# A change to a kernel

A Trainium2 kernel in raw Bass. Each change is traced through the code before it is run; then its result is given, and at the end why.

## The inputs

From the reference program:

~~~python
kernel_name = 'mk_flamingo_gated_d2_seqx_r4_70f2af'
~~~

The reference program's inputs, by name, type and shape:

~~~text
x: float32 [4, 512, 256]
ctx_1024: float32 [4, 64, 256]
mask_1x1xSxS2_ik0: int32 [1, 1, 512, 64]
g_xattn: float32 [2]
g_ffn: float32 [2]
L0_xattn_Wq: float32 [256, 256]
L0_xattn_Wk: float32 [256, 256]
L0_xattn_Wv: float32 [256, 256]
L0_xattn_Wo: float32 [256, 256]
L0_ffn_Wr: float32 [256, 8]
L0_ffn_br: float32 [8]
L0_ffn_W1: float32 [8, 256, 1024]
L0_ffn_b1: float32 [8, 1024]
L0_ffn_W2: float32 [8, 1024, 512]
L0_ffn_b2: float32 [8, 512]
L0_ffn_W3: float32 [8, 512, 256]
L0_ffn_b3: float32 [8, 256]
L1_xattn_Wq_w: float32 [256, 256]
L1_xattn_Wq_b: float32 [256]
L1_xattn_Wk_w: float32 [256, 256]
L1_xattn_Wk_b: float32 [256]
L1_xattn_Wv_w: float32 [256, 256]
L1_xattn_Wv_b: float32 [256]
L1_xattn_Wo_w: float32 [256, 256]
L1_xattn_Wo_b: float32 [256]
L1_ffn_gate_w: float32 [2, 256]
L1_ffn_w1: float32 [2, 256, 1024]
L1_ffn_b1: float32 [2, 1024]
L1_ffn_w2: float32 [2, 1024, 256]
L1_ffn_b2: float32 [2, 256]
L1_ffn_sw1: float32 [256, 1024]
L1_ffn_sb1: float32 [1024]
L1_ffn_sw2: float32 [1024, 256]
L1_ffn_sb2: float32 [256]
~~~

## The kernel

This version passes the check below. Parts that the changes do not touch are left out, as marked.

~~~python
import numpy as np
from contextlib import ExitStack
import concourse.bass as bass
from concourse import mybir
F32 = mybir.dt.float32
F32R = mybir.dt.float32r
BF16 = mybir.dt.bfloat16
I32 = mybir.dt.int32
ALU = mybir.AluOpType
ACT = mybir.ActivationFunctionType
AX = mybir.AxisListType
B, S, D = 4, 512, 256
KEYS = 64
HEADS = 16
HD = D // HEADS
P = 128
T = B * S
NT = T // P
TB = S // P
C = D // P
PAIRS = HEADS // 2
HPC = HEADS // C
E0, F1, F2 = 8, 1024, 512
E1, FH = 2, 1024
M1, M2, MH = F1 // P, F2 // P, FH // P
SLOT = 256
HALVES = SLOT // P
SLOTS0 = T // SLOT + E0 - 1
SLOTS1 = T // SLOT + E1 - 1
EPS = 1e-5
MASKED = -1e9 * HD ** 0.5
SCALE = HD ** -0.5
RSQRT_SEED = 0x5F3759DF
VIS = 16
META = 32
def f32(ap):
    return ap.bitcast(F32)
def mm3(nc, out, wh, wl, xh, xl, start, stop):
    nc.tensor.matmul(out, wh, xh, start=start, stop=False)
    nc.tensor.matmul(out, wh, xl, start=False, stop=False)
    return nc.tensor.matmul(out, wl, xh, start=False, stop=stop)
# ... lines 42 to 57 left out
def attention_phase(nc, k, L, io):
    soft = L == 1
    E = E1 if soft else E0
    ctx = ExitStack()
    with ctx:
        def sb(name, shape, dt=F32):
            return ctx.enter_context(nc.sbuf_tensor(f"{name}_{L}", shape, dt))
        def sem(name):
            return ctx.enter_context(nc.semaphore(f"{name}_{L}"))
# ... lines 67 to 111 left out
        s_done, p_ok, pv_done, oh_ok, ol_ok = (sem(n) for n in ("s_done", "p_ok", "pv_done", "oh_ok", "ol_ok"))
        y_done, y_used, lg_done, lg_ok = (sem(n) for n in ("y_done", "y_used", "lg_done", "lg_ok"))
        xr_ok, vz0 = sem("xr_ok"), sem("vz0")
        if soft:
# ... lines 116 to 118 left out
        WQ, WK, WV, WO = range(4)
        ps = k["ps"]
        STEPS = B + 2
        CLD = 16 * (6 if soft else 2)
        block = ctx.enter_context(nc.Block())
        @block.sync
        def _(sp):
            if not soft:
                for b in range(B):
                    sp.dma_start(k["x"][:, b * TB:(b + 1) * TB, :], io["x"][b]).then_inc(x_ld[b], 16)
                    if b == 0:
                        sp.dma_start(k["ctx_raw"][:], io["ctx"]).then_inc(ctx_ld, 16)
                        sp.dma_start(w_raw[:], io["wa"][L]).then_inc(w_ld, 16)
                sp.dma_start(k["g_raw"][:], io["g"]).then_inc(g_ld, 16)
                sp.dma_start(br[:], io["br"]).then_inc(c_ld, 16)
                sp.dma_start(rw[:], io["rw"][L]).then_inc(c_ld, 16)
                sp.wait_ge(z_ok, 1)
                nz = 0
                for scratch in ("xs0", "ys0", "xs1", "ys1"):
                    rows = k[scratch].shape[0]
                    for a in range(0, rows, 1024):
                        n = min(1024, rows - a)
                        sp.dma_start(k[scratch][a:a + n, :].rearrange("(p r) d -> p (r d)", p=P),
                                     k["zeros"][:, 0:n // P * D]).then_inc(z_st, 16)
                        nz += 16
                sp.wait_ge(z_st, nz)
            else:
                sp.dma_start(w_raw[:], io["wa"][L]).then_inc(w_ld, 16)
                for dst, src in ((bq, "bq"), (bk, "bk"), (bv, "bv"), (bo, "bo"), (mask_i, "mask")):
                    sp.dma_start(dst[:], io[src]).then_inc(c_ld, 16)
                sp.dma_start(rw[:], io["rw"][L]).then_inc(c_ld, 16)
        @block.gpsimd
        def _(pool):
            if not soft:
                nc.gpsimd.memset(k["ident"][:], 0.0).then_inc(i_ok, 1)
                nc.gpsimd.memset(k["head_rows"][:], 1.0).then_inc(i_ok, 1)
                nc.gpsimd.memset(k["below"][:], 1.0).then_inc(i_ok, 1)
                pool.wait_ge(i_ok, 3)
                nc.gpsimd.affine_select(out=k["ident"][:], in_=k["ident"][:], compare_op=ALU.not_equal, fill=1.0,
                                        base=0, pattern=[[-1, P]], channel_multiplier=1).then_inc(i_ok, 1)
                nc.gpsimd.affine_select(out=k["head_rows"][:], in_=k["head_rows"][:], compare_op=ALU.is_ge, fill=0.0,
                                        base=0, pattern=[[-HD, HPC]], channel_multiplier=1).then_inc(i_ok, 1)
                pool.wait_ge(i_ok, 5)
                nc.gpsimd.affine_select(out=k["head_rows"][:], in_=k["head_rows"][:], compare_op=ALU.is_ge, fill=0.0,
                                        base=HD - 1, pattern=[[HD, HPC]], channel_multiplier=-1).then_inc(mk_ok, 1)
                nc.gpsimd.affine_select(out=k["below"][:], in_=k["below"][:], compare_op=ALU.is_gt, fill=0.0,
                                        base=0, pattern=[[1, P]], channel_multiplier=-1).then_inc(mk_ok, 1)
                nc.gpsimd.memset(k["zeros"][:], 0.0).then_inc(z_ok, 1)
                nc.gpsimd.memset(k["ones_b"][:], 1.0).then_inc(mk_ok, 1)
                nc.gpsimd.memset(k["den_w"][:], 0.0).then_inc(mk_ok, 1)
                pool.wait_ge(mk_ok, 4)
                nc.gpsimd.memset(k["den_w"][0:KEYS, 0:HD], 1.0).then_inc(mk_ok, 1)
                pool.wait_ge(mk_ok, 5)
                nc.gpsimd.memset(k["den_w"][KEYS:P, HD:2 * HD], 1.0).then_inc(mk_ok, 1)
                pool.wait_ge(mk_ok, 6)
            nc.gpsimd.memset(vz[:], 0.0).then_inc(vz0, 1)
            if soft:
                for n in range(NT):
                    if n == 0:
                        pool.wait_ge(fill_ok, 1)
                    pool.wait_ge(s_used, 2 * n + 1)
                    nc.gpsimd.tensor_tensor(sc[:, n % 2], sc[:, n % 2],
                                            fill[:, n % TB, None, :].to_broadcast([P, HEADS, KEYS]), ALU.add).then_inc(sm_ok, 1)
        @block.scalar
        def _(act):
            def to_hi(dst, src, done, waits):
                for s_, v_ in waits:
                    act.wait_ge(s_, v_)
                nc.scalar.activation(dst, src, ACT.Copy).then_inc(done, 1)
            if not soft:
                to_hi(k["ctx_hi"][:], k["ctx_raw"][:, :, :, None, :].to_broadcast([P, C, B, 2, KEYS]), ctxh_ok, [(ctx_ld, 16)])
            to_hi(w_hi[:], w_raw[:], wh_ok, [(w_ld, 16)])
            if not soft:
# ... lines 192 to 210 left out
            def transposed_hi(dst):
                trn[0] += 1
                act.wait_ge(tr_done, trn[0])
                nc.scalar.activation(dst, ps[:, 0:2, :], ACT.Copy).then_inc(th_ok, 1)
            def attend(b):
                for j in range(PAIRS):
                    n = b * PAIRS + j
                    act.wait_ge(s_done, n + 1)
                    if n >= 3:
                        act.wait_ge(pv_done, n - 2)
                    nc.scalar.activation(prob[:, n % 3, :], ps[:, 4 + n % 2, :], ACT.Sigmoid, scale=SCALE).then_inc(p_ok, 1)
# ... lines 222 to 258 left out
        def _(dve):
            chain = [0]
            def link(ins):
                chain[0] += 1
                ins.then_inc(dve_chain, 1)
                dve.wait_ge(dve_chain, chain[0])
# ... lines 265 to 290 left out
            def transposed_lo(b):
                dve.wait_ge(th_ok, thn[0])
                nc.vector.tensor_tensor(k["xT_lo"][:, :, b * S:(b + 1) * S], ps[:, 0:2, :],
                                        f32(k["xT_hi"][:, :, b * S:(b + 1) * S]), ALU.subtract).then_inc(tl_ok, 1)
            def attend(b):
                for c in range(C):
                    dve.wait_ge(pv_done, b * PAIRS + (c + 1) * PAIRS // C)
                    if b >= 2 and c == 0:
                        dve.wait_ge(y_done, TB * (b - 1))
                    link(nc.vector.tensor_copy(oT_hi[:, b % 2, c], ps[:, 6 + c, :]))
                    nc.vector.tensor_tensor(oT_lo[:, b % 2, c], ps[:, 6 + c, :], f32(oT_hi[:, b % 2, c]), ALU.subtract).then_inc(ol_ok, 1)
            def attend_soft(b):
                def second_half(n, i):
                    dve.wait_ge(pt_done, n + 1)
                    nc.vector.tensor_copy(pT[:, 4:8, i * P:(i + 1) * P], ps[:, 5, :].rearrange("p (j q) -> p j q", j=4)).then_inc(pt_ok, 1)
# ... lines 306 to 320 left out
                for c in range(C):
                    link(nc.vector.reciprocal(den_r[:], ps[:, 4 + c, :]))
                    link(nc.vector.tensor_tensor(oN[:], ps[:, 6 + c, :], den_r[:], ALU.mult))
                    if b >= 2 and c == 0:
                        dve.wait_ge(y_done, TB * (b - 1))
                    link(nc.vector.tensor_copy(oT_hi[:, b % 2, c], oN[:]))
                    last = nc.vector.tensor_tensor(oT_lo[:, b % 2, c], oN[:], f32(oT_hi[:, b % 2, c]), ALU.subtract)
                last.then_inc(ol_ok, 1)
            def back(b):
                for i in range(TB):
                    n = b * TB + i
                    dve.wait_ge(y_done, n + 1)
                    if n == 0 and not soft:
                        dve.wait_ge(tg_ok, 1)
                    if soft:
                        nc.vector.tensor_tensor(yb[:], ps[:, 2 + n % 2, 0:D], bo[:], ALU.add).then_inc(y_used, 1)
                        dve.wait_ge(y_used, n + 1)
                        link(nc.vector.scalar_tensor_tensor(out=k["x"][:, n, :], in0=yb[:], scalar=k["tg"][:, L:L + 1],
                                                            in1=k["x"][:, n, :], op0=ALU.mult, op1=ALU.add))
                    else:
                        nc.vector.scalar_tensor_tensor(out=k["x"][:, n, :], in0=ps[:, 2 + n % 2, 0:D], scalar=k["tg"][:, L:L + 1],
                                                       in1=k["x"][:, n, :], op0=ALU.mult, op1=ALU.add).then_inc(y_used, 1)
                dve.wait_ge(y_used, (b + 1) * TB)
                normalise(range(b * TB, (b + 1) * TB), lambda i, t: k["xn"][:, t, :], xn_ok)
                if soft:
                    thn[0] += 1
# ... lines 347 to 354 left out
            if not soft:
                dve.wait_ge(ctxh_ok, 1)
                nc.vector.tensor_tensor(k["ctx_lo"][:].rearrange("p c b t n -> p (c b) t n"),
                                        k["ctx_raw"][:].rearrange("p c b n -> p (c b) n")[:, :, None, :].to_broadcast([P, C * B, 2, KEYS]),
                                        f32(k["ctx_hi"][:].rearrange("p c b t n -> p (c b) t n")), ALU.subtract).then_inc(ctxl_ok, 1)
            dve.wait_ge(wh_ok, 1)
            nc.vector.tensor_tensor(w_lo[:], w_raw[:], f32(w_hi[:]), ALU.subtract).then_inc(wl_ok, 1)
# ... lines 362 to 397 left out
        def _(pe):
# ... lines 399 to 474 left out
            def back(b):
                pe.wait_ge(ol_ok, (1 if soft else C) * (b + 1))
                pe.wait_ge(ql_ok, min(b + 3, B))
                for i in range(TB):
                    n = b * TB + i
                    if n >= 2:
                        pe.wait_ge(y_used, n - 1)
                    if i == 0 and b:
                        pe.wait_ge(lg_ok, b)
                    for c in range(C):
                        t = slice(i * P, (i + 1) * P)
                        last = mm3(nc, ps[:, 2 + n % 2, 0:D], oT_hi[:, b % 2, c, t], oT_lo[:, b % 2, c, t],
                                   w_hi[:, WO, c, :], w_lo[:, WO, c, :], c == 0, c == C - 1)
                    last.then_inc(y_done, 1)
                eight_transposes(lambda i, c: k["xn"][:, b * TB + i, c * P:(c + 1) * P], tn[0] + 1)
                if not soft:
                    tn[1] += 1
# ... lines 492 to 507 left out
            for m in range(C):
                for c in range(C):
                    w = slice(m * P, (m + 1) * P)
                    last = mm3(nc, ps[:, 4 + m, 0:B * KEYS], w_hi[:, WK, c, w], w_lo[:, WK, c, w],
                               k["ctx_hi"][:, c, :, 0, :], k["ctx_lo"][:, c, :, 0, :], c == 0, c == C - 1)
            last.then_inc(kp_done, 1)
            for b in range(B):
                if b >= 2:
                    pe.wait_ge(vz_ok, b - 1)
                for c in range(C):
                    last = mm3(nc, ps[:, 6 + b % 2, 0:D], k["ctx_hi"][:, c, b].rearrange("p t n -> p (t n)"),
                               k["ctx_lo"][:, c, b].rearrange("p t n -> p (t n)"), w_hi[:, WV, c, :], w_lo[:, WV, c, :], c == 0, c == C - 1)
                last.then_inc(vp_done, 1)
# ... lines 521 to 540 left out
def routing_phase(nc, k, L):
    E = E1 if L else E0
    lg, pos, meta, xs = (k[f"{n}{L}"] for n in ("lg", "pos", "meta", "xs"))
    ctx = ExitStack()
    with ctx:
        def sb(name, shape, dt=F32):
            return ctx.enter_context(nc.sbuf_tensor(f"r_{name}_{L}", shape, dt))
        def sem(name):
            return ctx.enter_context(nc.semaphore(f"r_{name}_{L}"))
# ... lines 550 to 558 left out
        over = sb("over", [P, E, T // SLOT])
# ... lines 560 to 571 left out
        def _(pool):
            for e in range(E):
                nc.gpsimd.memset(rank[:, e:e + 1], float(E - e)).then_inc(consts, 1)
            for j in range(T // SLOT):
                nc.gpsimd.memset(step[:, j:j + 1], float(j * SLOT)).then_inc(consts, 1)
            nc.gpsimd.memset(ones[:], 1.0).then_inc(consts, 1)
            nc.gpsimd.memset(ends[:, 0:1], 0.0).then_inc(consts, 1)
            nc.gpsimd.memset(seen[:, 0:1], 0.0).then_inc(consts, 1)
            nc.gpsimd.memset(meta[:], 0).then_inc(consts, 1)
            nc.gpsimd.memset(inside[:], 1.0).then_inc(consts, 1)
            pool.wait_ge(consts, E + T // SLOT + 5)
            nc.gpsimd.memset(inside[:, :, 0:1], 0.0).then_inc(consts, 1)
            pool.wait_ge(pos_ok, 1)
            for t in range(NT):
                pool.indirect_dma_start(out=xs, out_offset=bass.IndirectOffsetOnAxis(ap=pos[:, t:t + 1], axis=0),
                                        in_=k["xn"][:, t, :], in_offset=None).then_inc(scat, 16)
            pool.wait_ge(scat, 16 * NT)
        @block.scalar
        def _(act):
            if L:
                act.wait_ge(exp_in, 1)
                nc.scalar.activation(eq[:], eq[:], ACT.Exp).then_inc(exp_ok, 1)
        @block.vector
        def _(dve):
            chain = [0]
            def link(ins):
                chain[0] += 1
                ins.then_inc(chain_s, 1)
                dve.wait_ge(chain_s, chain[0])
            def first_best(src):
                link(nc.vector.tensor_reduce(top[:], src, AX.X, ALU.max))
                link(nc.vector.tensor_tensor(eq[:], src, top[:, :, None].to_broadcast([P, NT, E]), ALU.is_ge))
                link(nc.vector.tensor_tensor(eq[:], eq[:], rank[:, None, :].to_broadcast([P, NT, E]), ALU.mult))
                link(nc.vector.tensor_reduce(top[:], eq[:], AX.X, ALU.max))
                link(nc.vector.tensor_tensor(oh[:], eq[:], top[:, :, None].to_broadcast([P, NT, E]), ALU.is_ge))
            dve.wait_ge(consts, E + T // SLOT + 6)
            if L:
                link(nc.vector.tensor_reduce(top[:], lg[:], AX.X, ALU.max))
                nc.vector.tensor_tensor(eq[:], lg[:], top[:, :, None].to_broadcast([P, NT, E]), ALU.subtract).then_inc(exp_in, 1)
                dve.wait_ge(exp_ok, 1)
                link(nc.vector.tensor_copy(lg[:], eq[:]))
            first_best(lg[:])
            nc.vector.tensor_copy(oh_b[:], oh[:]).then_inc(oh_ok, 1)
            dve.wait_ge(pre_ok, 1)
            link(nc.vector.tensor_copy(tot[:], ps[:, 1, 0:NT * E].rearrange("p (t e) -> p e t", e=E)))
            link(nc.vector.tensor_tensor_scan(upto[:].rearrange("p e t -> p (e t)"), inside[:].rearrange("p e t -> p (e t)"),
                                              tot[:].rearrange("p e t -> p (e t)"), 0.0, ALU.mult, ALU.add))
            link(nc.vector.tensor_tensor(over[:], upto[:, :, NT - 1:NT].to_broadcast([P, E, T // SLOT]),
                                         step[:, None, :].to_broadcast([P, E, T // SLOT]), ALU.is_gt))
            link(nc.vector.tensor_reduce(slots[:], over[:], AX.X, ALU.add))
            link(nc.vector.tensor_scalar(some[:], slots[:], 0.0, None, ALU.is_gt))
            link(nc.vector.tensor_tensor_scan(ends[:, 1:E + 1], ones[:], slots[:], 0.0, ALU.mult, ALU.add))
            link(nc.vector.tensor_tensor_scan(seen[:, 1:E + 1], ones[:], some[:], 0.0, ALU.mult, ALU.add))
            link(nc.vector.tensor_copy(meta[0:1, 0:E + 1], ends[0:1, :]))
            link(nc.vector.tensor_copy(meta[0:1, VIS:VIS + E + 1], seen[0:1, :]))
            link(nc.vector.tensor_tensor(tot[:], upto[:], tot[:], ALU.subtract))
            link(nc.vector.tensor_scalar(slots[:], ends[:, 0:E], float(SLOT), None, ALU.mult))
            link(nc.vector.tensor_tensor(tot[:], tot[:], slots[:, :, None].to_broadcast([P, E, NT]), ALU.add))
            link(nc.vector.tensor_tensor(place[:], ps[:, 0, 0:NT * E].rearrange("p (t e) -> p t e", e=E),
                                         tot[:].rearrange("p e t -> p t e"), ALU.add))
            link(nc.vector.tensor_tensor(place[:], place[:], oh[:], ALU.mult))
            link(nc.vector.tensor_reduce(posf[:], place[:], AX.X, ALU.add))
            nc.vector.tensor_copy(pos[:], posf[:]).then_inc(pos_ok, 1)
        @block.tensor
        def _(pe):
            pe.wait_ge(oh_ok, 1)
            rows = oh_b[:].rearrange("p t e -> p (t e)")
            nc.tensor.matmul(ps[:, 0, 0:NT * E], k["below"][:], rows, start=True, stop=True)
            nc.tensor.matmul(ps[:, 1, 0:NT * E], k["ones_b"][:], rows, start=True, stop=True).then_inc(pre_ok, 1)
def slots_of(eng, meta, e, most):
    n0 = eng.value_load(meta[0:1, bass.ds(e, 1)], min_val=0, max_val=most - 1)
    n1 = eng.value_load(meta[0:1, bass.ds(e + 1, 1)], min_val=0, max_val=most)
    v = eng.value_load(meta[0:1, bass.ds(e + VIS, 1)], min_val=0, max_val=E0)
    return n0, n1, v
def experts_phase(nc, k, io):
    BL = M1 + M2
    ctx = ExitStack()
    with ctx:
        def sb(name, shape, dt=F32):
            return ctx.enter_context(nc.sbuf_tensor(f"e_{name}", shape, dt))
        def sem(name):
            return ctx.enter_context(nc.semaphore(f"e_{name}"))
        w1_raw, w2_raw, w3_raw = sb("w1_raw", [P, C, F1]), sb("w2_raw", [P, M1, F2]), sb("w3_raw", [P, M2, D])
        w1_hi, w2_hi, w3_hi = sb("w1_hi", [P, C, F1], F32R), sb("w2_hi", [P, M1, F2], F32R), sb("w3_hi", [P, M2, D], F32R)
        w1_lo, w2_lo, w3_lo = sb("w1_lo", [P, C, F1], F32R), sb("w2_lo", [P, M1, F2], F32R), sb("w3_lo", [P, M2, D], F32R)
        b1, b2, b3 = sb("b1", [P, E0 * M1]), sb("b2", [P, E0 * M2]), sb("b3", [P, E0 * D])
        xg = sb("xg", [P, HALVES, D])
        gT_hi, gT_lo = sb("gT_hi", [P, C, SLOT], F32R), sb("gT_lo", [P, C, SLOT], F32R)
        h32 = sb("h32", [P, 2, SLOT])
        h_hi, h_lo = sb("h_hi", [P, BL, SLOT], F32R), sb("h_lo", [P, BL, SLOT], F32R)
        yo = sb("yo", [P, HALVES, D])
        tick, tick_ok = sb("tick", [P, 3]), sem("tick_ok")
        b_ld, w1_ld, w2_ld, w3_ld, xg_ld, y_st = (sem(n) for n in ("b_ld", "w1_ld", "w2_ld", "w3_ld", "xg_ld", "y_st"))
        w1h_ok, w1l_ok, w2h_ok, w2l_ok, w3h_ok, w3l_ok = (sem(n) for n in ("w1h_ok", "w1l_ok", "w2h_ok", "w2l_ok", "w3h_ok", "w3l_ok"))
        gt_done, gh_ok, gl_ok, hb_done = (sem(n) for n in ("gt_done", "gh_ok", "gl_ok", "hb_done"))
        gelu_ok, hh_ok, hl_ok, y_done, y_used = (sem(n) for n in ("gelu_ok", "hh_ok", "hl_ok", "y_done", "y_used"))
        ps, meta, xs, ys = k["ps"], k["meta0"], k["xs0"], k["ys0"]
        xs_v = xs.rearrange("(s t p) d -> s p t d", p=P, t=HALVES)
        block = ctx.enter_context(nc.Block())
        @block.sync
        def _(sp):
            for dst, src in ((b1, "b1"), (b2, "b2"), (b3, "b3")):
                sp.dma_start(dst[:], io[src]).then_inc(b_ld, 16)
            with sp.Fori(0, E0) as e:
                n0, n1, v = slots_of(sp, meta, e, SLOTS0)
                with sp.If(n0 < n1):
                    sp.wait_ge(w1l_ok, v)
                    sp.dma_start(w1_raw[:], io["W1"][bass.ds(e * P, P)]).then_inc(w1_ld, 16)
                    sp.wait_ge(w2l_ok, v * M1)
                    sp.dma_start(w2_raw[:], io["W2"][bass.ds(e * P, P)]).then_inc(w2_ld, 16)
                    sp.wait_ge(w3l_ok, v)
                    sp.dma_start(w3_raw[:], io["W3"][bass.ds(e * P, P)]).then_inc(w3_ld, 16)
                sp.end_ifs()
        @block.gpsimd
        def _(pool):
            def slot(s, v=None, n0=None):
                pool.wait_ge(gt_done, s + 1)
                pool.dma_start(xg[:], xs[bass.ds((s + 1) * SLOT, SLOT), :].rearrange("(t p) d -> p t d", p=P)).then_inc(xg_ld, 16)
                if v is not None:
                    pool.wait_ge(w2_ld, 16 * v + 16)
                    pool.wait_ge(hb_done, n0 * BL)
                    nc.gpsimd.tensor_tensor(tick[:, 1:2], tick[:, 0:1], tick[:, 0:1], ALU.add)
                    for m in range(M1):
                        nc.gpsimd.tensor_copy(w2_hi[:, m], w2_raw[:, m]).then_inc(w2h_ok, 1)
                    pool.wait_ge(w3_ld, 16 * v + 16)
                    pool.wait_ge(y_done, n0 * HALVES)
                    nc.gpsimd.tensor_tensor(tick[:, 2:3], tick[:, 0:1], tick[:, 0:1], ALU.add)
                    nc.gpsimd.tensor_copy(w3_hi[:], w3_raw[:]).then_inc(w3h_ok, 1)
                pool.wait_ge(y_used, HALVES * s + HALVES + 1)
                pool.dma_start(ys[bass.ds(s * SLOT, SLOT), :].rearrange("(t p) d -> p t d", p=P), yo[:]).then_inc(y_st, 16)
            nc.gpsimd.memset(tick[:], 0.0).then_inc(tick_ok, 1)
            pool.wait_ge(tick_ok, 1)
            pool.dma_start(xg[:], xs[0:SLOT, :].rearrange("(t p) d -> p t d", p=P)).then_inc(xg_ld, 16)
            with pool.Fori(0, E0) as e:
                n0, n1, v = slots_of(pool, meta, e, SLOTS0)
                with pool.If(n0 < n1):
                    slot(n0, v, n0)
                    with pool.If(n0 + 1 < n1):
                        with pool.Fori(n0 + 1, n1) as s:
                            slot(s)
                    pool.end_ifs()
                pool.end_ifs()
            pool.wait_ge(y_st, n1 * 16)
        @block.scalar
        def _(act):
            def slot(s, e):
                for m in range(BL):
                    act.wait_ge(hb_done, s * BL + m + 1)
                    act.wait_ge(hl_ok, s * BL + m)
                    bias = b1[:, bass.ds(e * M1 + m, 1)] if m < M1 else b2[:, bass.ds(e * M2 + m - M1, 1)]
                    nc.scalar.activation(h32[:, m % 2], ps[:, 2 + m % 2, 0:SLOT], ACT.Gelu, bias=bias).then_inc(gelu_ok, 1)
                    if m == M1 - 1:
                        transposed(s + 1)
            def transposed(s):
                act.wait_ge(gt_done, s + 1)
                nc.scalar.activation(gT_hi[:], ps[:, 0, :].rearrange("p (c n) -> p c n", c=C), ACT.Copy).then_inc(gh_ok, 1)
            act.sem_inc(gelu_ok, 2)
            transposed(0)
            act.wait_ge(b_ld, 48)
            with act.Fori(0, E0) as e:
                n0, n1, v = slots_of(act, meta, e, SLOTS0)
                with act.If(n0 < n1):
                    act.wait_ge(w1_ld, 16 * v + 16)
                    act.wait_ge(hb_done, n0 * BL)
                    nc.scalar.activation(w1_hi[:], w1_raw[:], ACT.Copy).then_inc(w1h_ok, 1)
                    with act.Fori(n0, n1) as s:
                        slot(s, e)
                act.end_ifs()
        @block.vector
        def _(dve):
            def transposed(s):
                dve.wait_ge(gh_ok, s + 1)
                nc.vector.tensor_tensor(gT_lo[:], ps[:, 0, :].rearrange("p (c n) -> p c n", c=C), f32(gT_hi[:]),
                                        ALU.subtract).then_inc(gl_ok, 1)
            def slot(s, e, v=None):
                for m in range(BL):
                    n = s * BL + m
                    dve.wait_ge(gelu_ok, n + 3)
                    nc.vector.tensor_copy(h_hi[:, m], h32[:, m % 2]).then_inc(hh_ok, 1)
                    dve.wait_ge(hh_ok, n + 1)
                    nc.vector.tensor_tensor(h_lo[:, m], h32[:, m % 2], f32(h_hi[:, m]), ALU.subtract).then_inc(hl_ok, 1)
                    if v is not None and m < M1:
                        dve.wait_ge(w2h_ok, v * M1 + m + 1)
                        nc.vector.tensor_tensor(w2_lo[:, m], w2_raw[:, m], f32(w2_hi[:, m]), ALU.subtract).then_inc(w2l_ok, 1)
                    if m == M1 - 1:
                        transposed(s + 1)
                if v is not None:
                    dve.wait_ge(w3h_ok, v + 1)
                    nc.vector.tensor_tensor(w3_lo[:], w3_raw[:], f32(w3_hi[:]), ALU.subtract).then_inc(w3l_ok, 1)
                dve.wait_ge(y_st, 16 * s)
                for t in range(HALVES):
                    dve.wait_ge(y_done, HALVES * s + t + 1)
                    nc.vector.tensor_tensor(yo[:, t], ps[:, 4 + t, 0:D], b3[:, bass.ds(e * D, D)], ALU.add).then_inc(y_used, 1)
            dve.sem_inc(hl_ok, 1)
            dve.sem_inc(y_used, 1)
            transposed(0)
            dve.wait_ge(b_ld, 48)
            with dve.Fori(0, E0) as e:
                n0, n1, v = slots_of(dve, meta, e, SLOTS0)
                with dve.If(n0 < n1):
                    dve.wait_ge(w1h_ok, v + 1)
                    nc.vector.tensor_tensor(w1_lo[:], w1_raw[:], f32(w1_hi[:]), ALU.subtract).then_inc(w1l_ok, 1)
                    slot(n0, e, v)
                    with dve.If(n0 + 1 < n1):
                        with dve.Fori(n0 + 1, n1) as s:
                            slot(s, e)
                    dve.end_ifs()
                dve.end_ifs()
        @block.tensor
        def _(pe):
            def transpose_slot(s):
                pe.wait_ge(xg_ld, 16 * s + 16)
                for c in range(C):
                    for t in range(HALVES):
                        last = nc.tensor.transpose(ps[:, 0, c * SLOT + t * P:c * SLOT + (t + 1) * P],
                                                   xg[:, t, c * P:(c + 1) * P], k["ident"][:])
                last.then_inc(gt_done, 1)
            def slot(s, v=None):
                pe.wait_ge(gl_ok, s + 1)
                if v is not None:
                    pe.wait_ge(w1l_ok, v + 1)
                for m in range(M1):
                    pe.wait_ge(gelu_ok, s * BL + m + 1)
                    w = slice(m * P, (m + 1) * P)
                    for c in range(C):
                        last = mm3(nc, ps[:, 2 + m % 2, 0:SLOT], w1_hi[:, c, w], w1_lo[:, c, w], gT_hi[:, c], gT_lo[:, c], c == 0, c == C - 1)
                    last.then_inc(hb_done, 1)
                transpose_slot(s + 1)
                for m in range(M2):
                    pe.wait_ge(gelu_ok, s * BL + M1 + m + 1)
                    w = slice(m * P, (m + 1) * P)
                    for j in range(M1):
                        if m == 0:
                            pe.wait_ge(hl_ok, s * BL + j + 2)
                            if v is not None:
                                pe.wait_ge(w2l_ok, v * M1 + j + 1)
                        last = mm3(nc, ps[:, 2 + m % 2, 0:SLOT], w2_hi[:, j, w], w2_lo[:, j, w], h_hi[:, j], h_lo[:, j], j == 0, j == M1 - 1)
                    last.then_inc(hb_done, 1)
                if v is not None:
                    pe.wait_ge(w3l_ok, v + 1)
                for t in range(HALVES):
                    pe.wait_ge(y_used, HALVES * s + t)
                    r = slice(t * P, (t + 1) * P)
                    for j in range(M2):
                        if t == 0:
                            pe.wait_ge(hl_ok, s * BL + M1 + j + 2)
                        last = mm3(nc, ps[:, 4 + t, 0:D], h_hi[:, M1 + j, r], h_lo[:, M1 + j, r], w3_hi[:, j], w3_lo[:, j], j == 0, j == M2 - 1)
                    last.then_inc(y_done, 1)
            transpose_slot(0)
            with pe.Fori(0, E0) as e:
                n0, n1, v = slots_of(pe, meta, e, SLOTS0)
                with pe.If(n0 < n1):
                    slot(n0, v)
                    with pe.If(n0 + 1 < n1):
                        with pe.Fori(n0 + 1, n1) as s:
                            slot(s)
                    pe.end_ifs()
                pe.end_ifs()
def combine_phase(nc, k, L, out=None):
    ctx = ExitStack()
    with ctx:
        yg = ctx.enter_context(nc.sbuf_tensor(f"yg_{L}", [P, NT, D], F32))
        got = [ctx.enter_context(nc.semaphore(f"got{b}_{L}")) for b in range(B)]
        x_ok = ctx.enter_context(nc.semaphore(f"x_ok_{L}"))
        o_st = ctx.enter_context(nc.semaphore(f"o_st_{L}"))
        pos, ys = k[f"pos{L}"], k[f"ys{L}"]
        block = ctx.enter_context(nc.Block())
        @block.gpsimd
        def _(pool):
            for t in range(NT):
                pool.indirect_dma_start(out=yg[:, t, :], out_offset=None, in_=ys,
                                        in_offset=bass.IndirectOffsetOnAxis(ap=pos[:, t:t + 1], axis=0)).then_inc(got[t // TB], 16)
        @block.vector
        def _(dve):
            for t in range(NT):
                if t % TB == 0:
                    dve.wait_ge(got[t // TB], 16 * TB)
                nc.vector.scalar_tensor_tensor(out=k["x"][:, t, :], in0=yg[:, t, :], scalar=k["tg"][:, 2 + L:3 + L],
                                               in1=k["x"][:, t, :], op0=ALU.mult, op1=ALU.add).then_inc(x_ok, 1)
        if out is not None:
            @block.sync
            def _(sp):
                for b in range(B):
                    sp.wait_ge(x_ok, (b + 1) * TB)
                    sp.dma_start(out[b], k["x"][:, b * TB:(b + 1) * TB, :]).then_inc(o_st, 16)
                sp.wait_ge(o_st, 16 * B)
def last_ffn_phase(nc, k, io):
    FF = E1 + 1
    UNITS = T // SLOT
    ctx = ExitStack()
    with ctx:
        def sb(name, shape, dt=F32):
            return ctx.enter_context(nc.sbuf_tensor(f"f_{name}", shape, dt))
        def sem(name):
            return ctx.enter_context(nc.semaphore(f"f_{name}"))
        xn = k["xn"][:].rearrange("p t d -> p (t d)")
        raw = xn[:, 0:C * FH]
        rb_w = xn[:, C * FH:C * FH + MH * P].rearrange("p (m n) -> p m n", m=MH)
        xg = xn[:, 12 * D:14 * D].rearrange("p (t d) -> p t d", t=HALVES)
        yo = xn[:, 14 * D:16 * D].rearrange("p (t d) -> p t d", t=HALVES)
        w1_hi, w1_lo = sb("w1_hi", [P, FF, C, FH], F32R), sb("w1_lo", [P, FF, C, FH], F32R)
        w2_hi, w2_lo = sb("w2_hi", [P, FF, MH, D], F32R), sb("w2_lo", [P, FF, MH, D], F32R)
        b1, b2 = sb("b1", [P, FF * MH]), sb("b2", [P, FF, D])
        rb = sb("rb", [P, E1 * MH])
        rb_hi, rb_lo = sb("rb_hi", [P, MH, P], F32R), sb("rb_lo", [P, MH, P], F32R)
        row = sb("row", [P, E1, D])
        gT_hi, gT_lo = sb("gT_hi", [P, C, SLOT], F32R), sb("gT_lo", [P, C, SLOT], F32R)
        h32 = sb("h32", [P, 2, SLOT])
        h_hi, h_lo = sb("h_hi", [P, MH, SLOT], F32R), sb("h_lo", [P, MH, SLOT], F32R)
        chain_s = sem("chain")
        b_ld, w_ld, wh_ok, wl_ok, xg_ld, y_st = (sem(n) for n in ("b_ld", "w_ld", "wh_ok", "wl_ok", "xg_ld", "y_st"))
        rb_ok, row_done, row_ok = sem("rb_ok"), sem("row_done"), sem("row_ok")
        gt_done, gh_ok, gl_ok, hb_done = (sem(n) for n in ("gt_done", "gh_ok", "gl_ok", "hb_done"))
        relu_ok, hh_ok, hl_ok, y_done, y_used = (sem(n) for n in ("relu_ok", "hh_ok", "hl_ok", "y_done", "y_used"))
        ps, meta, xs, ys = k["ps"], k["meta1"], k["xs1"], k["ys1"]
        ORDER = [(2, 0), (2, 1), (0, 1), (1, 1), (0, 0), (1, 0)]
        block = ctx.enter_context(nc.Block())
        def parts(f, which):
            if which == 0:
                return w1_hi[:, f].rearrange("p c n -> p (c n)"), w1_lo[:, f].rearrange("p c n -> p (c n)")
            return w2_hi[:, f].rearrange("p m n -> p (m n)"), w2_lo[:, f].rearrange("p m n -> p (m n)")
        @block.sync
        def _(sp):
            sp.dma_start(b1[:], io["fb1"]).then_inc(b_ld, 16)
            sp.dma_start(b2[:].rearrange("p f d -> p (f d)"), io["fb2"]).then_inc(b_ld, 16)
            for n, (f, which) in enumerate(ORDER):
                if n:
                    sp.wait_ge(wl_ok, n)
                sp.dma_start(raw, io["fw"][which, f]).then_inc(w_ld, 16)
        @block.gpsimd
        def _(pool):
            def slot(s):
                pool.wait_ge(gt_done, s + 1)
                pool.dma_start(xg, xs[bass.ds((s + 1) * SLOT, SLOT), :].rearrange("(t p) d -> p t d", p=P)).then_inc(xg_ld, 16)
                pool.wait_ge(y_used, HALVES * (s + UNITS) + HALVES + 1)
                pool.dma_start(ys[bass.ds(s * SLOT, SLOT), :].rearrange("(t p) d -> p t d", p=P), yo).then_inc(y_st, 16)
            pool.dma_start(xg, xs[0:SLOT, :].rearrange("(t p) d -> p t d", p=P)).then_inc(xg_ld, 16)
            for e in range(E1):
                n0, n1, _ = slots_of(pool, meta, e, SLOTS1)
                with pool.If(n0 < n1):
                    with pool.Fori(n0, n1) as s:
                        slot(s)
                pool.end_ifs()
            pool.wait_ge(y_st, n1 * 16)
        @block.scalar
        def _(act):
            def hidden(u, f):
                for m in range(MH):
                    act.wait_ge(hb_done, u * MH + m + 1)
                    act.wait_ge(hl_ok, u * MH + m)
                    nc.scalar.activation(h32[:, m % 2], ps[:, 2 + m % 2, 0:SLOT], ACT.Relu,
                                         bias=b1[:, f * MH + m:f * MH + m + 1]).then_inc(relu_ok, 1)
            def transposed(s):
                act.wait_ge(gt_done, s + 1)
                nc.scalar.activation(gT_hi[:], ps[:, 0, :].rearrange("p (c n) -> p c n", c=C), ACT.Copy).then_inc(gh_ok, 1)
            act.sem_inc(relu_ok, 2)
            for n, (f, which) in enumerate(ORDER):
                act.wait_ge(w_ld, 16 * (n + 1))
                nc.scalar.activation(parts(f, which)[0], raw, ACT.Copy).then_inc(wh_ok, 1)
            act.wait_ge(b_ld, 32)
            transposed(0)
            with act.Fori(0, UNITS) as u:
                hidden(u, E1)
            for e in range(E1):
                n0, n1, _ = slots_of(act, meta, e, SLOTS1)
                with act.If(n0 < n1):
                    with act.Fori(n0, n1) as s:
                        hidden(s + UNITS, e)
                        transposed(s + 1)
                act.end_ifs()
        @block.vector
        def _(dve):
            chain = [0]
            def link(ins):
                chain[0] += 1
                ins.then_inc(chain_s, 1)
                dve.wait_ge(chain_s, chain[0])
            def transposed(s):
                dve.wait_ge(gh_ok, s + 1)
                nc.vector.tensor_tensor(gT_lo[:], ps[:, 0, :].rearrange("p (c n) -> p c n", c=C), f32(gT_hi[:]),
                                        ALU.subtract).then_inc(gl_ok, 1)
            def hidden(u):
                for m in range(MH):
                    n = u * MH + m
                    dve.wait_ge(relu_ok, n + 3)
                    nc.vector.tensor_copy(h_hi[:, m], h32[:, m % 2]).then_inc(hh_ok, 1)
                    dve.wait_ge(hh_ok, n + 1)
                    nc.vector.tensor_tensor(h_lo[:, m], h32[:, m % 2], f32(h_hi[:, m]), ALU.subtract).then_inc(hl_ok, 1)
            dve.sem_inc(hl_ok, 1)
            dve.sem_inc(y_used, 1)
            for n, (f, which) in enumerate(ORDER):
                dve.wait_ge(wh_ok, n + 1)
                hi, lo = parts(f, which)
                nc.vector.tensor_tensor(lo, raw, f32(hi), ALU.subtract).then_inc(wl_ok, 1)
            dve.wait_ge(b_ld, 32)
            link(nc.vector.tensor_scalar(rb[:], b1[:, 0:E1 * MH], 0.0, None, ALU.max))
            for e in range(E1):
                link(nc.vector.tensor_copy(rb_w, rb[:, e * MH:(e + 1) * MH, None].to_broadcast([P, MH, P])))
                if e:
                    dve.wait_ge(row_done, e)
                link(nc.vector.tensor_copy(rb_hi[:], rb_w))
                nc.vector.tensor_tensor(rb_lo[:], rb_w, f32(rb_hi[:]), ALU.subtract).then_inc(rb_ok, 1)
                dve.wait_ge(rb_ok, e + 1)
            link(nc.vector.tensor_tensor(row[:, 0], b2[:, 0], b2[:, 1], ALU.add))
            link(nc.vector.tensor_tensor(row[:, 0], row[:, 0], b2[:, E1], ALU.add))
            link(nc.vector.tensor_copy(row[:, 1], row[:, 0]))
            dve.wait_ge(row_done, E1)
            for e in range(E1):
                last = nc.vector.tensor_tensor(row[:, e], row[:, e], ps[:, 7 - e, 0:D], ALU.add)
            last.then_inc(row_ok, 1)
            transposed(0)
            with dve.Fori(0, UNITS) as u:
                hidden(u)
                for t in range(HALVES):
                    dve.wait_ge(y_done, HALVES * u + t + 1)
                    xt = k["x"][:, bass.ds(u * HALVES + t, 1), :].rearrange("p t d -> p (t d)")
                    nc.vector.scalar_tensor_tensor(out=xt, in0=ps[:, 4 + t, 0:D], scalar=k["tg"][:, 3:4], in1=xt,
                                                   op0=ALU.mult, op1=ALU.add).then_inc(y_used, 1)
            dve.wait_ge(row_ok, 1)
            for e in range(E1):
                n0, n1, _ = slots_of(dve, meta, e, SLOTS1)
                with dve.If(n0 < n1):
                    with dve.Fori(n0, n1) as s:
                        hidden(s + UNITS)
                        transposed(s + 1)
                        dve.wait_ge(y_st, 16 * s)
                        for t in range(HALVES):
                            dve.wait_ge(y_done, HALVES * (s + UNITS) + t + 1)
                            nc.vector.tensor_tensor(yo[:, t], ps[:, 4 + t, 0:D], row[:, e], ALU.add).then_inc(y_used, 1)
                dve.end_ifs()
        @block.tensor
        def _(pe):
            def transpose_slot(s):
                pe.wait_ge(xg_ld, 16 * s + 16)
                for c in range(C):
                    for t in range(HALVES):
                        last = nc.tensor.transpose(ps[:, 0, c * SLOT + t * P:c * SLOT + (t + 1) * P],
                                                   xg[:, t, c * P:(c + 1) * P], k["ident"][:])
                last.then_inc(gt_done, 1)
            def unit(u, f, xh, xl, between):
                for m in range(MH):
                    pe.wait_ge(relu_ok, u * MH + m + 1)
                    w = slice(m * P, (m + 1) * P)
                    for c in range(C):
                        last = mm3(nc, ps[:, 2 + m % 2, 0:SLOT], w1_hi[:, f, c, w], w1_lo[:, f, c, w], xh(c), xl(c), c == 0, c == C - 1)
                    last.then_inc(hb_done, 1)
                between()
                for t in range(HALVES):
                    pe.wait_ge(y_used, HALVES * u + t)
                    r = slice(t * P, (t + 1) * P)
                    for j in range(MH):
                        if t == 0:
                            pe.wait_ge(hl_ok, u * MH + j + 2)
                        last = mm3(nc, ps[:, 4 + t, 0:D], h_hi[:, j, r], h_lo[:, j, r], w2_hi[:, f, j], w2_lo[:, f, j], j == 0, j == MH - 1)
                    last.then_inc(y_done, 1)
            transpose_slot(0)
            for e in range(E1):
                pe.wait_ge(wl_ok, 3 + e)
                pe.wait_ge(rb_ok, e + 1)
                for j in range(MH):
                    last = mm3(nc, ps[:, 6 + e, 0:D], rb_hi[:, j], rb_lo[:, j], w2_hi[:, e, j], w2_lo[:, e, j], j == 0, j == MH - 1)
                last.then_inc(row_done, 1)
            with pe.Fori(0, UNITS) as u:
                unit(u, E1, lambda c: k["xT_hi"][:, c, bass.ds(u * SLOT, SLOT)],
                     lambda c: k["xT_lo"][:, c, bass.ds(u * SLOT, SLOT)], lambda: None)
            pe.wait_ge(wl_ok, len(ORDER))
            for e in range(E1):
                n0, n1, _ = slots_of(pe, meta, e, SLOTS1)
                with pe.If(n0 < n1):
                    with pe.Fori(n0, n1) as s:
                        pe.wait_ge(gl_ok, s + 1)
                        unit(s + UNITS, e, lambda c: gT_hi[:, c], lambda c: gT_lo[:, c], lambda: transpose_slot(s + 1))
                pe.end_ifs()
def build(nc, io, out):
    ctx = ExitStack()
    with ctx:
        def sb(name, shape, dt=F32):
            return ctx.enter_context(nc.sbuf_tensor(name, shape, dt))
        k = {
            "ps": ctx.enter_context(nc.psum_tensor("psum", [P, 8, 512], F32)),
            "x": sb("x_res", [P, NT, D]),
            "xn": sb("x_norm", [P, NT, D]),
            "ident": sb("ident", [P, P]),
            "head_rows": sb("head_rows", [P, HPC]),
            "below": sb("below", [P, P], BF16),
            "ones_b": sb("ones_b", [P, P], BF16),
            "den_w": sb("den_w", [P, 2 * HD]),
            "g_raw": sb("g_raw", [P, 4]), "tg": sb("tg", [P, 4]),
            "ctx_hi": sb("ctx_hi", [P, C, B, 2, KEYS], F32R), "ctx_lo": sb("ctx_lo", [P, C, B, 2, KEYS], F32R),
            "lg0": sb("lg0", [P, NT, E0]), "lg1": sb("lg1", [P, NT, E1]),
            "pos0": sb("pos0", [P, NT], I32), "pos1": sb("pos1", [P, NT], I32),
            "meta0": sb("meta0", [1, META], I32), "meta1": sb("meta1", [1, META], I32),
        }
        for L, most in ((0, SLOTS0), (1, SLOTS1)):
            for n in ("xs", "ys"):
                k[f"{n}{L}"] = nc.dram_tensor(f"{n}{L}", ((most + 1) * SLOT, D), F32, kind="Internal").ap()
        for L in range(2):
            with ExitStack() as inner:
                def isb(name, shape, dt=F32):
                    return inner.enter_context(nc.sbuf_tensor(f"{name}_{L}", shape, dt))
# ... lines 1072 to 1082 left out
def kernel(**inputs):
# ... lines 1084 to 1086 left out
    def split_rows(w):
        w = w.reshape(*w.shape[:-2], w.shape[-2] // P, P, w.shape[-1])
        return np.ascontiguousarray(np.swapaxes(w, -3, -2))
    def columns(b):
        return np.ascontiguousarray(b.reshape(-1, P).T)
# ... lines 1092 to 1095 left out
    arrays = {
# ... lines 1097 to 1106 left out
        "W1": split_rows(a["L0_ffn_W1"]).reshape(E0 * P, C, F1),
        "W2": split_rows(a["L0_ffn_W2"]).reshape(E0 * P, M1, F2),
        "W3": split_rows(a["L0_ffn_W3"]).reshape(E0 * P, M2, D),
        "b1": columns(a["L0_ffn_b1"]), "b2": columns(a["L0_ffn_b2"]), "b3": a["L0_ffn_b3"].reshape(1, E0 * D),
# ... lines 1111 to 1115 left out
    ap = {n: nc.dram_tensor(f"in_{n}", v.shape, mybir.dt.from_np(v.dtype), kind="ExternalInput").ap() for n, v in arrays.items()}
    out = nc.dram_tensor("out_0", (T, D), F32, kind="ExternalOutput").ap()
# ... lines 1118 to 1127 left out
~~~

## The check

Each version is built for the chip and then run in the instruction-level simulator with its race detector on. The run must end, and the outputs must be finite and agree with the reference within bounds. A version can fail by a data race, a semaphore race, a deadlock, NaN or inf, wrong values, a read of memory that it has not written, or a refusal by the build. The simulator fills memory that was never written with NaN and refuses most reads of bytes that still belong to an earlier tile. The race detector takes semaphore waits and drains, with what follows from them, as order. Queue order serves between TensorE's matmuls and transposes, except in the row-tile case below; on another engine it does not order a compute instruction's write after an earlier compute instruction's read, whatever the distance. It also counts as data races, when nothing orders them, two engines on one PSUM bank and 32-partition quadrant, reads included; two matmuls from different row tiles of one tiling mode into one bank and quadrant; and two Pool instructions in which different Q7 cores both read or both write the same 16 partitions, the cores being counted from each operand's start partition. A wait on an engine's compute instruction covers its earlier compute instructions. Most reads of SBUF or PSUM bytes last written under another tensor's name are refused, padding included.

## Change 1, to the kernel above

~~~diff
--- before.py
+++ after.py
@@ -675,11 +675,11 @@
             with sp.Fori(0, E0) as e:
                 n0, n1, v = slots_of(sp, meta, e, SLOTS0)
                 with sp.If(n0 < n1):
-                    sp.wait_ge(w1l_ok, v)
+                    sp.wait_ge(w1l_ok, v + 1)
                     sp.dma_start(w1_raw[:], io["W1"][bass.ds(e * P, P)]).then_inc(w1_ld, 16)
-                    sp.wait_ge(w2l_ok, v * M1)
+                    sp.wait_ge(w2l_ok, v * M1 + 1)
                     sp.dma_start(w2_raw[:], io["W2"][bass.ds(e * P, P)]).then_inc(w2_ld, 16)
-                    sp.wait_ge(w3l_ok, v)
+                    sp.wait_ge(w3l_ok, v + 1)
                     sp.dma_start(w3_raw[:], io["W3"][bass.ds(e * P, P)]).then_inc(w3_ld, 16)
                 sp.end_ifs()
         @block.gpsimd
@@ -689,18 +689,19 @@
                 pool.dma_start(xg[:], xs[bass.ds((s + 1) * SLOT, SLOT), :].rearrange("(t p) d -> p t d", p=P)).then_inc(xg_ld, 16)
                 if v is not None:
                     pool.wait_ge(w2_ld, 16 * v + 16)
-                    pool.wait_ge(hb_done, n0 * BL)
+                    pool.wait_ge(hb_done, n0 * BL + 1)
                     nc.gpsimd.tensor_tensor(tick[:, 1:2], tick[:, 0:1], tick[:, 0:1], ALU.add)
                     for m in range(M1):
                         nc.gpsimd.tensor_copy(w2_hi[:, m], w2_raw[:, m]).then_inc(w2h_ok, 1)
                     pool.wait_ge(w3_ld, 16 * v + 16)
-                    pool.wait_ge(y_done, n0 * HALVES)
+                    pool.wait_ge(y_done, n0 * HALVES + 1)
                     nc.gpsimd.tensor_tensor(tick[:, 2:3], tick[:, 0:1], tick[:, 0:1], ALU.add)
                     nc.gpsimd.tensor_copy(w3_hi[:], w3_raw[:]).then_inc(w3h_ok, 1)
-                pool.wait_ge(y_used, HALVES * s + HALVES + 1)
+                pool.wait_ge(y_used, HALVES * s + HALVES + 2)
                 pool.dma_start(ys[bass.ds(s * SLOT, SLOT), :].rearrange("(t p) d -> p t d", p=P), yo[:]).then_inc(y_st, 16)
             nc.gpsimd.memset(tick[:], 0.0).then_inc(tick_ok, 1)
             pool.wait_ge(tick_ok, 1)
+            pool.dma_start(ys[SLOTS0 * SLOT:(SLOTS0 + 1) * SLOT, :].rearrange("(t p) d -> p t d", p=P), k["x"][:, 0:HALVES, :]).then_inc(y_st, 16)
             pool.dma_start(xg[:], xs[0:SLOT, :].rearrange("(t p) d -> p t d", p=P)).then_inc(xg_ld, 16)
             with pool.Fori(0, E0) as e:
                 n0, n1, v = slots_of(pool, meta, e, SLOTS0)
@@ -711,13 +712,13 @@
                             slot(s)
                     pool.end_ifs()
                 pool.end_ifs()
-            pool.wait_ge(y_st, n1 * 16)
+            pool.wait_ge(y_st, n1 * 16 + 16)
         @block.scalar
         def _(act):
             def slot(s, e):
                 for m in range(BL):
-                    act.wait_ge(hb_done, s * BL + m + 1)
-                    act.wait_ge(hl_ok, s * BL + m)
+                    act.wait_ge(hb_done, s * BL + m + 2)
+                    act.wait_ge(hl_ok, s * BL + m + 1)
                     bias = b1[:, bass.ds(e * M1 + m, 1)] if m < M1 else b2[:, bass.ds(e * M2 + m - M1, 1)]
                     nc.scalar.activation(h32[:, m % 2], ps[:, 2 + m % 2, 0:SLOT], ACT.Gelu, bias=bias).then_inc(gelu_ok, 1)
                     if m == M1 - 1:
@@ -732,7 +733,7 @@
                 n0, n1, v = slots_of(act, meta, e, SLOTS0)
                 with act.If(n0 < n1):
                     act.wait_ge(w1_ld, 16 * v + 16)
-                    act.wait_ge(hb_done, n0 * BL)
+                    act.wait_ge(hb_done, n0 * BL + 1)
                     nc.scalar.activation(w1_hi[:], w1_raw[:], ACT.Copy).then_inc(w1h_ok, 1)
                     with act.Fori(n0, n1) as s:
                         slot(s, e)
@@ -758,12 +759,12 @@
                 if v is not None:
                     dve.wait_ge(w3h_ok, v + 1)
                     nc.vector.tensor_tensor(w3_lo[:], w3_raw[:], f32(w3_hi[:]), ALU.subtract).then_inc(w3l_ok, 1)
-                dve.wait_ge(y_st, 16 * s)
+                dve.wait_ge(y_st, 16 * s + 16)
                 for t in range(HALVES):
-                    dve.wait_ge(y_done, HALVES * s + t + 1)
+                    dve.wait_ge(y_done, HALVES * s + t + 2)
                     nc.vector.tensor_tensor(yo[:, t], ps[:, 4 + t, 0:D], b3[:, bass.ds(e * D, D)], ALU.add).then_inc(y_used, 1)
-            dve.sem_inc(hl_ok, 1)
-            dve.sem_inc(y_used, 1)
+            for start, by in ((hl_ok, 2), (y_used, 2), (w1l_ok, 1), (w2l_ok, 1), (w3l_ok, 1)):
+                dve.sem_inc(start, by)
             transposed(0)
             dve.wait_ge(b_ld, 48)
             with dve.Fori(0, E0) as e:
@@ -789,7 +790,7 @@
             def slot(s, v=None):
                 pe.wait_ge(gl_ok, s + 1)
                 if v is not None:
-                    pe.wait_ge(w1l_ok, v + 1)
+                    pe.wait_ge(w1l_ok, v + 2)
                 for m in range(M1):
                     pe.wait_ge(gelu_ok, s * BL + m + 1)
                     w = slice(m * P, (m + 1) * P)
@@ -802,21 +803,23 @@
                     w = slice(m * P, (m + 1) * P)
                     for j in range(M1):
                         if m == 0:
-                            pe.wait_ge(hl_ok, s * BL + j + 2)
+                            pe.wait_ge(hl_ok, s * BL + j + 3)
                             if v is not None:
-                                pe.wait_ge(w2l_ok, v * M1 + j + 1)
+                                pe.wait_ge(w2l_ok, v * M1 + j + 2)
                         last = mm3(nc, ps[:, 2 + m % 2, 0:SLOT], w2_hi[:, j, w], w2_lo[:, j, w], h_hi[:, j], h_lo[:, j], j == 0, j == M1 - 1)
                     last.then_inc(hb_done, 1)
                 if v is not None:
-                    pe.wait_ge(w3l_ok, v + 1)
+                    pe.wait_ge(w3l_ok, v + 2)
                 for t in range(HALVES):
-                    pe.wait_ge(y_used, HALVES * s + t)
+                    pe.wait_ge(y_used, HALVES * s + t + 1)
                     r = slice(t * P, (t + 1) * P)
                     for j in range(M2):
                         if t == 0:
-                            pe.wait_ge(hl_ok, s * BL + M1 + j + 2)
+                            pe.wait_ge(hl_ok, s * BL + M1 + j + 3)
                         last = mm3(nc, ps[:, 4 + t, 0:D], h_hi[:, M1 + j, r], h_lo[:, M1 + j, r], w3_hi[:, j], w3_lo[:, j], j == 0, j == M2 - 1)
                     last.then_inc(y_done, 1)
+            pe.sem_inc(hb_done, 1)
+            pe.sem_inc(y_done, 1)
             transpose_slot(0)
             with pe.Fori(0, E0) as e:
                 n0, n1, v = slots_of(pe, meta, e, SLOTS0)
@@ -903,8 +906,9 @@
             def slot(s):
                 pool.wait_ge(gt_done, s + 1)
                 pool.dma_start(xg, xs[bass.ds((s + 1) * SLOT, SLOT), :].rearrange("(t p) d -> p t d", p=P)).then_inc(xg_ld, 16)
-                pool.wait_ge(y_used, HALVES * (s + UNITS) + HALVES + 1)
+                pool.wait_ge(y_used, HALVES * (s + UNITS) + HALVES + 2)
                 pool.dma_start(ys[bass.ds(s * SLOT, SLOT), :].rearrange("(t p) d -> p t d", p=P), yo).then_inc(y_st, 16)
+            pool.dma_start(ys[SLOTS1 * SLOT:(SLOTS1 + 1) * SLOT, :].rearrange("(t p) d -> p t d", p=P), k["xn"][:, 0:HALVES, :]).then_inc(y_st, 16)
             pool.dma_start(xg, xs[0:SLOT, :].rearrange("(t p) d -> p t d", p=P)).then_inc(xg_ld, 16)
             for e in range(E1):
                 n0, n1, _ = slots_of(pool, meta, e, SLOTS1)
@@ -912,13 +916,13 @@
                     with pool.Fori(n0, n1) as s:
                         slot(s)
                 pool.end_ifs()
-            pool.wait_ge(y_st, n1 * 16)
+            pool.wait_ge(y_st, n1 * 16 + 16)
         @block.scalar
         def _(act):
             def hidden(u, f):
                 for m in range(MH):
                     act.wait_ge(hb_done, u * MH + m + 1)
-                    act.wait_ge(hl_ok, u * MH + m)
+                    act.wait_ge(hl_ok, u * MH + m + 1)
                     nc.scalar.activation(h32[:, m % 2], ps[:, 2 + m % 2, 0:SLOT], ACT.Relu,
                                          bias=b1[:, f * MH + m:f * MH + m + 1]).then_inc(relu_ok, 1)
             def transposed(s):
@@ -957,8 +961,8 @@
                     nc.vector.tensor_copy(h_hi[:, m], h32[:, m % 2]).then_inc(hh_ok, 1)
                     dve.wait_ge(hh_ok, n + 1)
                     nc.vector.tensor_tensor(h_lo[:, m], h32[:, m % 2], f32(h_hi[:, m]), ALU.subtract).then_inc(hl_ok, 1)
-            dve.sem_inc(hl_ok, 1)
-            dve.sem_inc(y_used, 1)
+            dve.sem_inc(hl_ok, 2)
+            dve.sem_inc(y_used, 2)
             for n, (f, which) in enumerate(ORDER):
                 dve.wait_ge(wh_ok, n + 1)
                 hi, lo = parts(f, which)
@@ -994,7 +998,7 @@
                     with dve.Fori(n0, n1) as s:
                         hidden(s + UNITS)
                         transposed(s + 1)
-                        dve.wait_ge(y_st, 16 * s)
+                        dve.wait_ge(y_st, 16 * s + 16)
                         for t in range(HALVES):
                             dve.wait_ge(y_done, HALVES * (s + UNITS) + t + 1)
                             nc.vector.tensor_tensor(yo[:, t], ps[:, 4 + t, 0:D], row[:, e], ALU.add).then_inc(y_used, 1)
@@ -1017,11 +1021,11 @@
                     last.then_inc(hb_done, 1)
                 between()
                 for t in range(HALVES):
-                    pe.wait_ge(y_used, HALVES * u + t)
+                    pe.wait_ge(y_used, HALVES * u + t + 1)
                     r = slice(t * P, (t + 1) * P)
                     for j in range(MH):
                         if t == 0:
-                            pe.wait_ge(hl_ok, u * MH + j + 2)
+                            pe.wait_ge(hl_ok, u * MH + j + 3)
                         last = mm3(nc, ps[:, 4 + t, 0:D], h_hi[:, j, r], h_lo[:, j, r], w2_hi[:, f, j], w2_lo[:, f, j], j == 0, j == MH - 1)
                     last.then_inc(y_done, 1)
             transpose_slot(0)
~~~

### Trace

1. The hunks, in order.
 - Experts sync: waits on `w1l_ok`, `w2l_ok`, `w3l_ok` rise by 1.
 - Experts gpsimd: waits on `hb_done`, `y_done`, `y_used` rise by 1. A new DMA copies `k["x"][:, 0:HALVES, :]` into the last slot of `ys0` and adds 16 to `y_st`. The final `y_st` wait rises by 16.
 - Experts scalar: `hb_done` and `hl_ok` waits rise by 1.
 - Experts vector: `y_st` wait +16, `y_done` wait +1. `hl_ok` and `y_used` start at 2; `w1l_ok`, `w2l_ok`, `w3l_ok` start at 1.
 - Experts tensor: `w1l_ok`, `w2l_ok`, `w3l_ok`, `hl_ok`, `y_used` waits +1; `hb_done` and `y_done` start at 1.
 - Last FFN gpsimd: `y_used` wait +1. A new DMA copies `k["xn"][:, 0:HALVES, :]` into the last slot of `ys1`, adding 16 to `y_st`. Final wait +16.
 - Last FFN scalar, vector, tensor: `hl_ok` and `y_used` start at 2, with their waits +1; the `y_st` wait is +16.

2. Experts, weight semaphores. Does a shifted wait still name the same event? For the first visited expert v=0, `sp.wait_ge(w1l_ok, v + 1)` is met by DVE's start value 1, where the old wait was for 0. PE's `pe.wait_ge(w1l_ok, v + 2)` needs 2, meaning the start value plus the first `w1_lo` subtract. For v=1, SP needs 2, again the first subtract. `w2l_ok`: SP needs 8v+1, and PE at v=0, j=7 needs 9, which is start plus 8 subtracts. `w3l_ok` follows `w1l_ok`. All increments come from DVE alone.

3. Experts, `hb_done`. BL is 12. PE starts it at 1. ACT at s=0, m=0 waits for 2, the first matmul group; at m=11 it waits for 13, the twelfth. The `w1_hi` guard and the pool's guard, `n0 * BL + 1`, mean all groups of the earlier slots. At n0=3 that is 37 = 1+36, so the meaning is unchanged.

4. Experts, `hl_ok`. The start goes from 1 to 2. ACT at n=0 waits 1, at n=1 waits 2, at n=2 waits 3, which is the first `h_lo` subtract, freeing h32 half 0. PE's j+3 at s=0, j=0 is 3, that same subtract. At M2, `s * BL + M1 + j + 3` with j=3 is 14 = 2+12. Consistent.

5. Experts, `y_done` and `y_used`. `y_done` starts at 1, and DVE at s=0, t=0 waits 2, the first group. `y_used` starts at 2. PE at s=0 waits 1 and 2; at s=1, t=0 it waits 3, one add done, the read of bank 4. The pool's `HALVES * s + HALVES + 2` at s=0 is 4 = 2+2, both halves of `yo` written. Each event matches the old one.

6. Experts, `y_st`: can two DMAs in flight fill one wait? The Trainium skill warns that two DMAs sharing a semaphore can satisfy a count before either has landed whole. At s=0 DVE waits for 16. The slot 0 store is held behind `y_used` >= 4, which needs DVE's two adds issued after that wait. Only the dummy copy can then have counted. At s=1 the wait for 32 covers dummy plus store 0, and store 1 is held in the same way. The final wait, n1*16+16, counts every store plus the dummy.

7. Experts, new DMA operands. `ys0` has (SLOTS0+1)*256 rows, so the last slot is in bounds. The rearranged destination is [128, 2, 256] and the source `k["x"][:, 0:2, :]` is [128, 2, 256], both F32. Does anything write `x` during this phase? No line of the experts block does; `x` changes in the later combine block. Slot stores to `ys0` stop at row SLOTS0*256, because n1 is at most SLOTS0. No overlap appears.

8. Last FFN, shifted counts. `hl_ok` starts at 2; ACT waits u*8+m+1 and PE u*8+j+3, shifted like the experts. `y_used` starts at 2 and takes 2 per unit: PE at u=0 waits 1 and 2, and the pool at s=0 waits 2*8+2+2 = 20 = 2 + 16 + 2. `hb_done` and `y_done` have no start value here and their waits are unchanged.

9. Last FFN, `y_st`. DVE at s=0 waits 16, with only the dummy issued before store 0, which needs `y_used` 20. At s=1 it waits 32. The counts hold, but the dummy's source is still unexamined.

10. Last FFN, the dummy's source. The copy reads `k["xn"][:, 0:HALVES, :]`, that is, 2*256 = 512 floats at the start of each partition of x_norm. The same phase defines `xn = k["xn"][:].rearrange("p t d -> p (t d)")` and `raw = xn[:, 0:C * FH]`, which is floats 0 to 2047 of the same tensor. All 512 floats read lie inside `raw`.

11. Who writes `raw`, and when? SP runs `for n, (f, which) in enumerate(ORDER)`, with `if n: sp.wait_ge(wl_ok, n)` and then `sp.dma_start(raw, io["fw"][which, f])`. At n=0 there is no wait at all; SP issues it right after the two bias loads. The pool's dummy copy is the first instruction of the gpsimd block and also waits for nothing. So one DMA reads floats 0..511 while another writes them.

12. Could an indirect order exist? The dummy's completion is visible through `y_st`. That is waited on by DVE in the expert loop (`16 * s + 16`), after all the units, and by the pool at its end. SP never waits on `y_st`. Its later loads, n=1 to 5, wait on `wl_ok`, whose DVE subtracts depend on `wh_ok` and `w_ld`, none of which follow from the dummy. In the other direction, the pool waits on no `w_ld` before the dummy. The Trainium skill states that DMAs from different issuing engines share the 16 engines and interleave, and that only the completion semaphore gives order. Nothing closes this: the read of x_norm floats 0..511 and SP's write of `raw` are unordered, for all six loads.

13. Would the values show it? The last slot of `ys1` holds padding that the slot stores never touch, and each token's row lies in an earlier slot. The outputs would stay right; the fault is one of order only. In the experts phase the same kind of copy reads `k["x"]`, which has no writer there, so the two additions differ.

14. Remaining places. The `ys1` destination is in bounds at (SLOTS1+1)*256 rows with matching shapes. `xg` and `yo` begin at float 12*256, away from the 512 floats read. `sem_inc` on PE and DVE precedes the engine's own counted work, and each such semaphore keeps one incrementing engine. No wait was lowered and no cycle is added: every raised wait has a raised start or the dummy's 16.

15. Weighing. The shifted counts are equivalent, and the experts dummy is safe. The last FFN dummy reads x_norm while SP's first weight load writes the same bytes with no semaphore between, on every schedule. The forecast is a data race reported in the last FFN phase, with no earlier failure in the printed lines.

Verdict before the run: it fails with a data race (chance of passing: 4 in 100).

### Result

The version failed with a data race.

~~~text
RaceCondition: Single-core race (core 0)
WRITE(x_norm) without proper synchronization with prior op READ(x_norm) that updates f_y_st to 16, but this WRITE only waited on f_y_st >= 0. Both are SDMA packets (numbered per (queue, engine) ring, over the whole run, in the order their producers registered them): prior is packets on SWDGE queue 0 (qPoolDynamic) engines 0,1,2,3,4,5,6,7,8,9,10,11,12,13,14,15 (#74 on engine 0); current is packets on HWDGE queue of SP (qSPDynamicHW) engines 0,1,2,3,4,5,6,7,8,9,10,11,12,13,14,15 (#53 on engine 0): different DMA queues, and nothing but a waited semaphore orders packets across queues. Remedy: wait [cut]
Prior Instruction I-4752 :  PL DMACopy out=[dt.float32@ys1_set+589824:[[256, 128], [32768, 2], [1, 256]]] in=[dt.float32@x_norm_set:[[4096, 128], [256, 2], [1, 256]]] queue=qPoolDynamic mode=Copy oob_is_err=True cce_op=AluOpType.bypass single_packet=False ant_dge_precooked=False  update:S[f_y_st]+=16
Current Instruction I-4739 :  SP DMACopy out=[dt.float32@x_norm_set:[[4096, 128], [1, 2048]]] in=[dt.float32@in_fw_set+524288:[[2048, 128], [1, 2048]]] queue=qSPDynamicHW mode=Copy oob_is_err=True cce_op=AluOpType.bypass single_packet=False ant_dge_precooked=True  update:S[f_w_ld]+=16
~~~

## Trying a fix

Steps 10 to 12 found this. I-4752 is the Pool dummy, reading x_norm floats 0 to 511; I-4739 is SP's load into raw, which waited only on f_y_st >= 0. The copy needs a source whose next writer waits on it. The remedy is cut.

~~~diff
--- before.py
+++ after.py
@@ -909,5 +909,5 @@
                 pool.wait_ge(y_used, HALVES * (s + UNITS) + HALVES + 2)
                 pool.dma_start(ys[bass.ds(s * SLOT, SLOT), :].rearrange("(t p) d -> p t d", p=P), yo).then_inc(y_st, 16)
-            pool.dma_start(ys[SLOTS1 * SLOT:(SLOTS1 + 1) * SLOT, :].rearrange("(t p) d -> p t d", p=P), k["xn"][:, 0:HALVES, :]).then_inc(y_st, 16)
+            pool.dma_start(ys[SLOTS1 * SLOT:(SLOTS1 + 1) * SLOT, :].rearrange("(t p) d -> p t d", p=P), yo).then_inc(y_st, 16)
             pool.dma_start(xg, xs[0:SLOT, :].rearrange("(t p) d -> p t d", p=P)).then_inc(xg_ld, 16)
             for e in range(E1):
~~~

The copy now reads floats 3584 to 4095, outside raw, rb_w and xg. Their only writer here is DVE, after y_st >= 16*s + 16. At s=0 only the dummy can supply those 16, since store 0 needs y_used 20. Shape and counts stay, and x_norm was filled earlier, as the routing scatter read it. The remaining risk is a later fault hidden by this one; the shifted waits match their start values, so a pass is expected. Chance of passing: 93 in 100.

The patched version passed the check.

The pass confirms that the copy from `yo` is ordered before DVE's first write of `yo`; the patched version was not run on a chip. It cures the fault: the conflicting read is gone, and the existing `y_st` wait guards the new source. It gives up no overlap and no part of the change, and no printed line shows another place to mend. The counts were tested together, so no single hunk is proven alone.

## Why change 1 failed

The rule comes from the message and from the Trainium skill's DMA page: DMAs from different issuing engines interleave, and only a waited completion semaphore orders them. Before the change no copy read the start of x_norm in this phase, so the first load into `raw` could run without a wait.

On a chip the overlap is real, but the copied bytes go to the last slot of `ys1`, which the slot stores never reach. No output harm is shown by the printed lines; not run.

The trace in hindsight. Steps 10 to 12 decided it, and the result settles the question of step 12. Recounted: the offset 589824 in `ys1` is 9*256*256, so SLOTS1 = 8+2-1 = 9; the offset 524288 in the weights is 2*128*2048, the entry `(2, 0)` that heads `ORDER`, so the reported write is the load at n=0; PE's j+3 at M1+3 in the experts is 14. In step 14 only `xg` begins at float 12*256; `yo` begins at 14*256, also clear of the 512 floats read. Step 13's claim that values would stay right is reasoned from code and not run. The patched version keeps every shifted count, so its run supports steps 2 to 9 in the simulator.

To carry over. When a DMA is added, for whatever purpose, check every alias of its source for writes and every alias of its destination for reads and writes. A view such as `raw` over x_norm may be rewritten from another queue with no wait between. A conflicting access from another queue or engine has to be ordered with the DMA, directly or through other waits.
